# Re-splitting the softmax denominator sums between GpSimd and VectorE, with the bias add, normalisation and denominator matmuls moved to match

A Trainium2 kernel in raw Bass, reviewed for correctness before it was run.

## The reference

~~~python
import numpy as np
import jax
import jax.numpy as jnp
def _softmax(x, axis=-1):
    return jax.nn.softmax(x, axis=axis)
def _gelu(x):
    return jax.nn.gelu(x, approximate=True)
def _silu(x):
    return jax.nn.silu(x)
def _sigmoid(x):
    return jax.nn.sigmoid(x)
def _layernorm(x, axis=-1, eps=1e-5):
    m = jnp.mean(x, axis=axis, keepdims=True)
    v = jnp.var(x, axis=axis, keepdims=True)
    return (x - m) / jnp.sqrt(v + eps)
def _scatter_add(tgt, idx, src, axis=0):
    return tgt.at[idx].add(src)
def _segment_sum(src, seg, n):
    return jax.ops.segment_sum(src, seg, n)
kernel_name = 'mk_conv_preact_d2_conv_nchw768_15608b'
def setup_inputs(seed: int = 0):
    np.random.seed(seed)
    _w = jnp.asarray
    def _rec_inputs():
        import jax
        import jax.numpy as jnp
        _gk = jax.random.key(seed)
        x = -0.0001538 + 1 * jax.random.normal(jax.random.fold_in(_gk, 1), (8, 768, 32, 32), jnp.float32)
        return x
    x = _rec_inputs()
    def _L0_conv_setup():
        import jax, jax.numpy as jnp
        import numpy as np
        NUM_HEADS = 12
        key = jax.random.key(seed)
        k1, k2, k3 = jax.random.split(key, 3)
        B, C, H, W = (8, 768, 32, 32)
        x = jax.random.normal(k1, (B, C, H, W), dtype=jnp.float32)
        W_qkv = jax.random.normal(k2, (3 * C, C), dtype=jnp.float32) * C ** (-0.5)
        W_proj = jax.random.normal(k3, (C, C), dtype=jnp.float32) * C ** (-0.5)
        b_proj = jnp.zeros((C,), dtype=jnp.float32)
        return {'x': x, 'W_qkv': W_qkv, 'W_proj': W_proj, 'b_proj': b_proj}
    _L0_conv_all = _L0_conv_setup()
    _L0_conv_in = {k: v for k, v in _L0_conv_all.items() if k in ('W_qkv', 'W_proj', 'b_proj', )}
    del _L0_conv_all
    def _L1_conv_setup():
        import jax, jax.numpy as jnp
        from jax import lax
        import numpy as np
        H = W = 64
        SCALE = 64.0
        STRIDE = 16
        CHAN_PER_POS = 16
        KSIZE = 3
        SIGMA = 0.5
        BATCH = 16
        def _init_offset_grid():
            offs = []
            n = 3
            for ih in range(-n, n + 1):
                for iw in range(-n, n + 1):
                    if ih == 0 and iw == 0:
                        continue
                    offs.append([iw * STRIDE / SCALE, ih * STRIDE / SCALE])
            return np.array(offs, dtype=np.float32)
        def _displace(x, offset):
            B, C, h, w = x.shape
            F_off = offset.shape[0]
            bind = C // F_off
            off_px = offset * SCALE
            off_int = lax.stop_gradient(jnp.round(off_px))
            sub = off_px - off_int
            dx = jnp.repeat(off_int[:, 0].astype(jnp.int32), bind)
            dy = jnp.repeat(off_int[:, 1].astype(jnp.int32), bind)
            iy = jnp.arange(h)[None, :] - dy[:, None]
            ix = jnp.arange(w)[None, :] - dx[:, None]
            vy = (iy >= 0) & (iy < h)
            vx = (ix >= 0) & (ix < w)
            iyc = jnp.clip(iy, 0, h - 1)
            ixc = jnp.clip(ix, 0, w - 1)
            ch = jnp.arange(C)
            shifted = x[:, ch[:, None, None], iyc[:, :, None], ixc[:, None, :]]
            mask = (vy[:, :, None] & vx[:, None, :]).astype(x.dtype)
            shifted = shifted * mask[None]
            r = jnp.arange(KSIZE, dtype=x.dtype) - KSIZE // 2
            fx = r[None, :]
            fy = r[:, None]
            kx = fx[None] + sub[:, 0][:, None, None]
            ky = fy[None] + sub[:, 1][:, None, None]
            kern = jnp.exp(-(kx * kx + ky * ky) / (2.0 * SIGMA * SIGMA))
            kern = kern / kern.sum(axis=(1, 2), keepdims=True)
            kern_c = jnp.repeat(kern, bind, axis=0)
            out = lax.conv_general_dilated(shifted, kern_c[:, None, :, :], window_strides=(1, 1), padding='SAME', feature_group_count=C, dimension_numbers=('NCHW', 'OIHW', 'NCHW'))
            return out
        key = jax.random.key(seed)
        k1, k2 = jax.random.split(key)
        C = 48 * CHAN_PER_POS
        x = jax.random.normal(k1, (BATCH, C, H, W), dtype=jnp.float32)
        offset = jnp.asarray(_init_offset_grid()) + 0.01 * jax.random.normal(k2, (48, 2), dtype=jnp.float32)
        return {'x': x, 'offset': offset}
    _L1_conv_all = _L1_conv_setup()
    _L1_conv_in = {k: v for k, v in _L1_conv_all.items() if k in ('offset', )}
    del _L1_conv_all
    return {
        "x": x,
        "L0_conv_W_qkv": _L0_conv_in["W_qkv"],
        "L0_conv_W_proj": _L0_conv_in["W_proj"],
        "L0_conv_b_proj": _L0_conv_in["b_proj"],
        "L1_conv_offset": _L1_conv_in["offset"],
    }
def reference(x, L0_conv_W_qkv, L0_conv_W_proj, L0_conv_b_proj, L1_conv_offset):
    import jax
    import jax.numpy as jnp
    def _L0_conv_ref(x, W_qkv, W_proj, b_proj):
        import jax, jax.numpy as jnp
        import numpy as np
        NUM_HEADS = 12
        B, C, H, W = x.shape
        N = H * W
        nh = NUM_HEADS
        hd = C // nh
        scale = hd ** (-0.5)
        x_flat = jnp.swapaxes(x.reshape(B, C, N), 1, 2)
        qkv = x_flat @ W_qkv.T
        qkv = qkv.reshape(B, N, 3, nh, hd).transpose(2, 0, 3, 1, 4)
        q, k, v = (qkv[0], qkv[1], qkv[2])
        var_v = jnp.var(v, axis=-1, ddof=1, keepdims=True)
        var_k = jnp.var(k, axis=-1, ddof=1, keepdims=True)
        scores = var_v @ jnp.swapaxes(var_k, -2, -1) * scale
        attn = jax.nn.softmax(scores, axis=-1)
        out = attn @ v
        out = jnp.swapaxes(out, 1, 2).reshape(B, N, C)
        out = out @ W_proj.T + b_proj
        return jnp.swapaxes(out, 1, 2).reshape(B, C, H, W)
    def _L1_conv_ref(x, offset):
        import jax, jax.numpy as jnp
        from jax import lax
        import numpy as np
        H = W = 64
        SCALE = 64.0
        STRIDE = 16
        CHAN_PER_POS = 16
        KSIZE = 3
        SIGMA = 0.5
        BATCH = 16
        def _init_offset_grid():
            offs = []
            n = 3
            for ih in range(-n, n + 1):
                for iw in range(-n, n + 1):
                    if ih == 0 and iw == 0:
                        continue
                    offs.append([iw * STRIDE / SCALE, ih * STRIDE / SCALE])
            return np.array(offs, dtype=np.float32)
        def _displace(x, offset):
            B, C, h, w = x.shape
            F_off = offset.shape[0]
            bind = C // F_off
            off_px = offset * SCALE
            off_int = lax.stop_gradient(jnp.round(off_px))
            sub = off_px - off_int
            dx = jnp.repeat(off_int[:, 0].astype(jnp.int32), bind)
            dy = jnp.repeat(off_int[:, 1].astype(jnp.int32), bind)
            iy = jnp.arange(h)[None, :] - dy[:, None]
            ix = jnp.arange(w)[None, :] - dx[:, None]
            vy = (iy >= 0) & (iy < h)
            vx = (ix >= 0) & (ix < w)
            iyc = jnp.clip(iy, 0, h - 1)
            ixc = jnp.clip(ix, 0, w - 1)
            ch = jnp.arange(C)
            shifted = x[:, ch[:, None, None], iyc[:, :, None], ixc[:, None, :]]
            mask = (vy[:, :, None] & vx[:, None, :]).astype(x.dtype)
            shifted = shifted * mask[None]
            r = jnp.arange(KSIZE, dtype=x.dtype) - KSIZE // 2
            fx = r[None, :]
            fy = r[:, None]
            kx = fx[None] + sub[:, 0][:, None, None]
            ky = fy[None] + sub[:, 1][:, None, None]
            kern = jnp.exp(-(kx * kx + ky * ky) / (2.0 * SIGMA * SIGMA))
            kern = kern / kern.sum(axis=(1, 2), keepdims=True)
            kern_c = jnp.repeat(kern, bind, axis=0)
            out = lax.conv_general_dilated(shifted, kern_c[:, None, :, :], window_strides=(1, 1), padding='SAME', feature_group_count=C, dimension_numbers=('NCHW', 'OIHW', 'NCHW'))
            return out
        return _displace(x, offset)
    def _gn(v, G=32, eps=1e-5):
        B_, C_, H_, W_ = v.shape
        g = v.reshape(B_, G, C_ // G, H_, W_)
        m = jnp.mean(g, axis=(2, 3, 4), keepdims=True)
        s = jnp.var(g, axis=(2, 3, 4), keepdims=True)
        return ((g - m) / jnp.sqrt(s + eps)).reshape(v.shape)
    def _ln_c(v, eps=1e-6):
        m = jnp.mean(v, axis=1, keepdims=True)
        s = jnp.var(v, axis=1, keepdims=True)
        return (v - m) / jnp.sqrt(s + eps)
    def _ln_t(v, eps=1e-5):
        m = jnp.mean(v, axis=-1, keepdims=True)
        s = jnp.var(v, axis=-1, keepdims=True)
        return (v - m) / jnp.sqrt(s + eps)
    def _to_tokens(v):
        B_, C_, H_, W_ = v.shape
        return v.reshape(B_, C_, H_ * W_).transpose(0, 2, 1)
    def _from_tokens(t, like):
        B_, C_, H_, W_ = like.shape
        return t.transpose(0, 2, 1).reshape(B_, C_, H_, W_)
    x = x + _L0_conv_ref(_gn(x), L0_conv_W_qkv, L0_conv_W_proj, L0_conv_b_proj)
    x = x + _L1_conv_ref(_gn(x), L1_conv_offset)
    return x
_drawn_inputs = setup_inputs
def setup_inputs(seed=0):
    import zlib
    import numpy as np
    out = dict(_drawn_inputs(seed))
    spreads = {'L0_conv_b_proj': (0.0, 0.1)}
    factors = {}
    for name, (base, spread) in spreads.items():
        noise = np.random.default_rng([zlib.crc32(name.encode()), seed]).standard_normal(out[name].shape)
        drawn = base * np.exp(spread * noise) if base else spread * noise
        out[name] = jnp.asarray(drawn.astype(out[name].dtype))
    for name, factor in factors.items():
        out[name] = (out[name] * factor).astype(out[name].dtype)
    return out
~~~

## The kernel before

This version passed the check below.

Parts that the change does not touch are left out, as marked.

~~~python
from contextlib import ExitStack
import concourse.bass as bass
from concourse import mybir
F32 = mybir.dt.float32
F16 = mybir.dt.float16
I32 = mybir.dt.int32
ALU = mybir.AluOpType
ACT = mybir.ActivationFunctionType
AX_X = mybir.AxisListType.X
ABSMAX = bass.bass_isa.ReduceOp.absmax
P = 128
def gn_attention_displace(nc, x, w_qkv, w_proj, b_proj, offset, out):
    B, C, H, W = x.shape
    N = H * W
    CT = C // P
    MT = N // P
    HALF = 512
    NH = 12
    HD = C // NH
    NP = NH // 2
    G = 32
    GC = C // G
    F = offset.shape[0]
    FC = C // F
    FPT = P // FC
    MARGIN = H * W + W
    ROW = N + 2 * MARGIN
    EPS = 1e-5
    KV = 2 * C
    CH = KV // HALF
    HPC = HALF // HD
    RING = 8
    H_UP = 64.0
    W_TOP = 16384.0
    V_DOWN = 2.0 ** -19
    RND = 12582912.0
    NT = NP * MT * 2
    PU = 2 * CT
    KU = CH * MT
    x_t = x.rearrange("b (t p) h w -> b p t (h w)", p=P)
    out_t = out.rearrange("b (t p) h w -> b p t (h w)", p=P)
    def scratch(name, shape, dt=F32):
        return nc.dram_tensor(name, shape, dt, kind="Internal").ap()
# ... lines 44 to 49 left out
    with ctx:
        def sb(name, shape, dt=F32):
            return ctx.enter_context(nc.sbuf_tensor(name, shape, dt))
        def sem(name):
            return ctx.enter_context(nc.semaphore(name))
# ... lines 55 to 58 left out
        o_sp = ox[:, 0:CT * N].bitcast(F16).rearrange("p (t s n) -> p t s n", t=CT, s=2)
        x1 = ox[:, CT * N:2 * CT * N].rearrange("p (t n) -> p t n", t=CT)
        vx = sb("vx", [P, CT * N])
        v_sb = vx[:, :].rearrange("p (m c) -> p m c", m=MT)
# ... lines 63 to 78 left out
        ones = sb("ones", [P, P])
        bias = sb("bias", [P, CT])
        taps = sb("taps", [P, CT, 2, 3])
        mask = sb("mask", [P, CT, W])
# ... lines 83 to 85 left out
        def small(parts, *shape):
# ... lines 87 to 91 left out
            if len(shape) == 2:
                v = v.rearrange("p (a b) -> p a b", b=shape[1])
            return v
        offc = small(P, CT, 2)
        offi = small(P, CT, 2)
# ... lines 97 to 128 left out
        ps = ctx.enter_context(nc.psum_tensor("ps", [P, 8, HALF], F32))
# ... lines 130 to 135 left out
        KH = ((0, 4), (4, NH))
# ... lines 137 to 181 left out
        s_coef = sem("s_coef")
        s_exp = sem("s_exp")
        s_pv = sem("s_pv")
        s_acc = sem("s_acc")
        s_accp = sem("s_accp")
        s_d = sem("s_d")
        s_dsb = sem("s_dsb")
        s_dt = sem("s_dt")
        s_rt = sem("s_rt")
        s_rrow = sem("s_rrow")
        s_r = sem("s_r")
        s_on = sem("s_on")
        s_ohi = sem("s_ohi")
        s_olo = sem("s_olo")
        s_x1in = sem("s_x1in")
        s_xb = sem("s_xb")
        s_pj = sem("s_pj")
        s_x1 = sem("s_x1")
        s_gn = sem("s_gn")
        s_gst = [sem(f"s_gst{i}") for i in range(2)]
        s_sh = [sem(f"s_sh{i}") for i in range(3)]
        s_msk = sem("s_msk")
        s_tap = sem("s_tap")
        s_pch = sem("s_pch")
        s_fin = sem("s_fin")
        s_out = sem("s_out")
        s_held_sp, s_held_pool, s_held_dve = sem("s_held_sp"), sem("s_held_pool"), sem("s_held_dve")
        block = ctx.enter_context(nc.Block())
        def hold(eng, s):
            eng.sem_inc(s, 1)
        def run(eng, first, body, last):
            first()
            with eng.Fori(0, B - 1) as b:
                body(b)
            last(B - 1)
        POOL_M = 5
        DVE_ADDS = [(s, m) for m in range(1, MT) for s in (0, 1) if not (s == 1 and m >= POOL_M)]
        NDA = len(DVE_ADDS)
        NPA = MT - POOL_M - 1
        def add_index(s, m):
            if s == 1 and m >= POOL_M:
                return True, max(m, POOL_M + 1) - POOL_M - 1
            return False, DVE_ADDS.index((s, max(m, 1)))
        WU = (KV // P + CT) * CT // 3
        def w_unit(u):
            if u < KV // P * CT // 3:
                r, k = divmod(u, CT)
                return wkv, scale[:, 0:1], wkv_nat, k, r
            r, k = divmod(u - KV // P * CT // 3, CT)
            return wp, scale[:, 1:2], wp_nat, k, r
        PCH = 4 * CT
        ACH = 5 * CH
        def group_stats_dma(sp, k, b):
            sp.wait_ge(s_stat[k], b + 1)
            sp.dma_start(cs_rows[k].rearrange("(t p) s -> p t s", p=P), mv[k][:, :, :]).then_inc(s_cs[k], 16)
            sp.wait_ge(s_cs[k], b * 16 + 16)
            sp.dma_start(gin[k][:, :, :], cs_rows[k].rearrange("(g c) s -> g c s", c=GC)).then_inc(s_gin[k], 16)
            sp.wait_ge(s_gout[k], b + 1)
            sp.dma_start(gs_rows[k].rearrange("(g c) s -> g c s", c=GC), gout[k][:, :, :]).then_inc(s_gs[k], 16)
            sp.wait_ge(s_gs[k], b * 16 + 16)
            sp.dma_start(rb[k][:, :, :], gs_rows[k].rearrange("(t p) s -> p t s", p=P)).then_inc(s_rb[k], 16)
        GCH = 6
        def group_stats_dve(dve, k, b, up):
            n = [0]
            def link(ins):
                n[0] += 1
                ins.then_inc(s_gch[k], 1)
                dve.wait_ge(s_gch[k], b * GCH + n[0])
            mean, var = gin[k][:, :, 0], gin[k][:, :, 1]
            g = gs[k]
            dve.wait_ge(s_gin[k], b * 16 + 16)
            link(nc.vector.tensor_reduce(g[:, 0:1], mean, AX_X, ALU.add))
            link(nc.vector.tensor_scalar(g[:, 1:2], g[:, 0:1], 1.0 / GC, None, ALU.mult))
            link(nc.vector.tensor_scalar(gd[k][:, :], mean, g[:, 1:2], None, ALU.subtract))
            link(nc.vector.tensor_tensor(gq[k][:, :], gd[k][:, :], gd[k][:, :], ALU.mult))
            link(nc.vector.tensor_tensor(gd[k][:, :], gq[k][:, :], var, ALU.add))
            link(nc.vector.tensor_reduce(g[:, 2:3], gd[k][:, :], AX_X, ALU.add))
            assert n[0] == GCH
            nc.vector.tensor_scalar(g[:, 3:4], g[:, 2:3], 1.0 / GC, EPS, ALU.mult, ALU.add).then_inc(s_gvar[k], 1)
            dve.wait_ge(s_pow[k], b + 1)
            nc.vector.tensor_scalar(gout[k][:, :, 0], gd[k][:, :], 0.0, g[:, 4:5], ALU.mult, ALU.add)
            nc.vector.tensor_scalar(g[:, 5:6], g[:, 1:2], g[:, 4:5], -1.0, ALU.mult, ALU.mult).then_inc(s_gvar[k], 1)
            dve.wait_ge(s_gvar[k], b * 3 + 2)
            nc.vector.tensor_scalar(gout[k][:, :, 1], gd[k][:, :], 0.0, g[:, 5:6], ALU.mult, ALU.add).then_inc(s_gvar[k], 1)
            dve.wait_ge(s_gvar[k], b * 3 + 3)
            nc.vector.tensor_scalar(gout[k][:, :, :], gout[k][:, :, :], up, None, ALU.mult).then_inc(s_gout[k], 1)
        def group_pow(pool, k, b):
            pool.wait_ge(s_gvar[k], b * 3 + 1)
            nc.gpsimd.tensor_tensor(gs[k][:, 4:5], gs[k][:, 3:4], mhalf[:, :], ALU.pow).then_inc(s_pow[k], 1)
        @block.sync
        def _(sp):
            starts_v = []
            def chain_b(b):
                for t in range(CT):
                    sp.dma_start(x1[:, t, :], x_t[b, :, t, :]).then_inc(s_x1in, 16)
                for p in range(NP):
                    for h in (2 * p + 4, 2 * p + 5):
# ... lines 279 to 292 left out
            def shift_in(b, t):
                sp.wait_ge(s_gst[t % 2], b * 48 + 16 * (t // 2 + 1))
                hold(sp, s_held_sp)
                if t >= 3:
                    sp.wait_ge(s_pch, b * PCH + 4 * (t - 3) + 2)
                hold(sp, s_held_sp)
                for f in range(FPT):
                    sp.dma_start(sh_t[t % 3][f * FC:(f + 1) * FC, :],
                                 shift_rows[t * P + f * FC:t * P + (f + 1) * FC,
                                            bass.ds(start_of(t * FPT + f), N)]).then_inc(s_sh[t % 3], 16)
            def start_of(f):
                return sp.value_load(starts_i[0:1, f:f + 1], min_val=0, max_val=2 * MARGIN)
            def layer1(b):
                group_stats_dma(sp, "y", b)
                for t in range(CT + 3):
# ... lines 308 to 312 left out
                    if t >= 3:
                        sp.wait_ge(s_fin, b * CT + t - 1)
                        hold(sp, s_held_sp)
                        sp.dma_start(out_t[b, :, t - 3, :], x1[:, t - 3, :]).then_inc(s_out, 16)
                sp.wait_ge(s_out, b * CT * 16 + CT * 16)
                hold(sp, s_held_sp)
            def first():
                sp.dma_start(wkv_nat[:, 0:CT, :], w_qkv[2 * C:3 * C, :].rearrange("(r p) c -> p r c", p=P)).then_inc(s_wkv_in, 16)
                sp.dma_start(wkv_nat[:, CT:2 * CT, :], w_qkv[C:2 * C, :].rearrange("(r p) c -> p r c", p=P)).then_inc(s_wkv_in, 16)
                sp.dma_start(wp_nat, w_proj.rearrange("(r p) c -> p r c", p=P)).then_inc(s_wp_in, 16)
                sp.dma_start(bias[:, :], b_proj.rearrange("(t p) -> p t", p=P), allow_slow_non_contiguous=True).then_inc(s_small_in, 16)
                sp.dma_start(offr[0:1, :, :], offset.rearrange("(a f) s -> a f s", a=1)).then_inc(s_small_in, 16)
                for t in range(CT):
                    for f in range(FPT):
                        n = t * FPT + f
                        sp.dma_start(offc[f * FC:(f + 1) * FC, t, :],
                                     offset[n:n + 1, :].broadcast_to((FC, 2))).then_inc(s_small_in, 16)
                sp.wait_ge(s_zeros, 1)
                for t in range(CT):
                    for at_ in (0, MARGIN + N):
                        sp.dma_start(shift_rows[t * P:(t + 1) * P, at_:at_ + MARGIN], zeros).then_inc(s_pads, 16)
                group_stats_dma(sp, "x", 0)
                sp.wait_ge(s_starts, 1)
                sp.wait_ge(s_pads, 2 * CT * 16)
            def body(b):
                chain_b(b)
                group_stats_dma(sp, "x", b + 1)
                layer1(b)
            def last(b):
                chain_b(b)
                layer1(b)
            run(sp, first, body, last)
        @block.gpsimd
        def _(pool):
            def make_h(b):
                group_pow(pool, "x", b)
                pool.wait_ge(s_rb["x"], b * 16 + 16)
                hold(pool, s_held_pool)
                for t in range(CT):
                    nc.gpsimd.tensor_scalar(x_in[:, t, :], x_in[:, t, :], rb["x"][:, t, 0:1], rb["x"][:, t, 1:2],
                                            ALU.mult, ALU.add).then_inc(s_hf, 1)
            def phase_b(b):
                pool.wait_ge(s_x1in, b * CT * 16 + CT * 16)
                hold(pool, s_held_pool)
                for t in range(CT):
                    nc.gpsimd.tensor_scalar(x1[:, t, :], x1[:, t, :], 1.0, bias[:, t:t + 1],
                                            ALU.mult, ALU.add).then_inc(s_xb, 1)
                for p in range(NP):
                    for m in range(POOL_M + 1, MT):
                        i = p * 2 * MT + 2 * m + 1
                        pool.wait_ge(s_exp, b * NT + i + 1)
                        n = m - POOL_M
                        if n == 1:
                            if p:
                                pool.wait_ge(s_d, b * NP + p)
                            one = ring[:, (i - 2) % RING, :]
                        else:
                            pool.wait_ge(s_accp, (b * NP + p) * NPA + n - 1)
                            one = acc_pool
                        nc.gpsimd.tensor_tensor(acc_pool, one, ring[:, i % RING, :], ALU.add).then_inc(s_accp, 1)
                    if p > 1:
                        o_first(b, p - 2)
            def o_first(b, p):
                pool.wait_ge(s_on, b * NP + p + 1)
                hold(pool, s_held_pool)
                nc.gpsimd.tensor_copy(o_sp[:, p, 0, :], r_sb).then_inc(s_ohi, 1)
            def layer1(b):
                group_pow(pool, "y", b)
                pool.wait_ge(s_rb["y"], b * 16 + 16)
                hold(pool, s_held_pool)
                for t in range(CT):
                    if t >= 2:
                        pool.wait_ge(s_gst[t % 2], b * 48 + 16 * (t // 2))
                        hold(pool, s_held_pool)
                    nc.gpsimd.tensor_scalar(gn_t[t % 2], x1[:, t, :], rb["y"][:, t, 0:1], rb["y"][:, t, 1:2],
                                            ALU.mult, ALU.add).then_inc(s_gn, 1)
            def first():
                nc.gpsimd.memset(zeros, 0.0).then_inc(s_zeros, 1)
                nc.gpsimd.memset(mhalf[:, :], -0.5).then_inc(s_const, 1)
                nc.gpsimd.memset(ones[:, :], 1.0).then_inc(s_const, 1)
                nc.gpsimd.memset(ident[:, :], 0.0).then_inc(s_ident, 1)
                nc.gpsimd.iota(cols, pattern=[[1, W]], base=0, channel_multiplier=0,
                               allow_small_or_imprecise_dtypes=True).then_inc(s_const, 1)
                pool.wait_ge(s_ident, 1)
                nc.gpsimd.affine_select(out=ident[:, :], in_=ident[:, :], compare_op=ALU.not_equal, fill=1.0,
                                        base=0, pattern=[[-1, P]], channel_multiplier=1).then_inc(s_ident, 1)
                pool.wait_ge(s_wmax, 4)
                nc.gpsimd.partition_all_reduce(wmax_all, wmax, P, ABSMAX).then_inc(s_wall, 1)
                pool.wait_ge(s_const, 3)
                make_h(0)
            def body(b):
                phase_b(b)
                make_h(b + 1)
                layer1(b)
            def last(b):
                phase_b(b)
                layer1(b)
            run(pool, first, body, last)
        @block.scalar
        def _(act):
            def make_h(b, room_free):
                for t in range(CT):
                    act.wait_ge(s_hf, b * CT + t + 1)
                    if t == 0 and room_free is not None:
                        act.wait_ge(s_ohi, room_free)
                        act.wait_ge(s_olo, room_free)
# ... lines 419 to 422 left out
            def phase_a(b, layer1_b):
                for u in range(KU):
# ... lines 425 to 430 left out
                    if u == 18:
# ... lines 432 to 436 left out
                        for h in range(4):
                            act.dma_start(a_sb[:, h, :], a_rows[h:h + 1, :].broadcast_to((P, N))).then_inc(s_a[h], 16)
                    if layer1_b is not None and u >= 5 and (u - 5) % 3 == 0 and (u - 5) // 3 < CT:
                        middle_tap(layer1_b, (u - 5) // 3)
            def last_o(b):
# ... lines 442 to 450 left out
            def phase_b(b):
                act.wait_ge(s_fin, b * CT + 1)
                for p in range(NP):
                    for m in range(MT):
                        for s in (0, 1):
                            h = 2 * p + s
                            i = (p * MT + m) * 2 + s
                            if s == 0 and m == 0 and p in (0, 2):
                                act.wait_ge(s_coef, b * 2 + p // 2 + 1)
                            if m == 0:
                                act.wait_ge(s_a[h % 4], b * 48 + 16 * (h // 4 + 1))
                            if i >= RING:
# ... lines 463 to 466 left out
                                if by_pool:
                                    act.wait_ge(s_accp, (b * NP + pj) * NPA + n + 1)
                                else:
                                    act.wait_ge(s_acc, (b * NP + pj) * NDA + n + 1)
                            nc.scalar.activation(ring[:, i % RING, :], a_sb[:, h % 4, :], ACT.Exp,
# ... lines 472 to 498 left out
        def _(dve):
# ... lines 500 to 502 left out
            def channel_aggregate(k, b):
                dve.wait_ge(s_bst[k], b * PU + PU)
                hold(dve, s_held_dve)
                for t in range(CT):
                    ins = nc.vector.bn_aggr(mv[k][:, t, :], bst[k][:, t, :, :].rearrange("p j s -> p (j s)"))
# ... lines 508 to 515 left out
            def phase_a(b, layer1_b):
                n = [0]
                def link(ins, hold=True):
                    n[0] += 1
                    ins.then_inc(s_ach, 1)
                    if hold:
                        dve.wait_ge(s_ach, b * ACH + n[0])
                for u in range(KU):
# ... lines 524 to 528 left out
                    if m == MT - 1:
# ... lines 530 to 532 left out
                        link(nc.vector.tensor_tensor(sq[:, :, :], dm[:, :, :], dm[:, :, :], ALU.mult))
                        link(nc.vector.tensor_tensor(dm[:, :, :], st[:, :, :, 2], st[:, :, :, 5], ALU.add))
                        link(nc.vector.tensor_scalar(sq[:, :, :], sq[:, :, :], HD / 4.0, None, ALU.mult))
                        link(nc.vector.tensor_tensor(dst, sq[:, :, :], dm[:, :, :], ALU.add))
                    if u == 2 * MT - 1:
                        nc.vector.tensor_scalar(av[:, :, :], m2[:, 0:NH, :], var_f[:, 0:1], None, ALU.mult).then_inc(s_av, 1)
# ... lines 539 to 541 left out
                    if u == 21:
                        k_scales(b, 0)
                    if layer1_b is not None and 5 <= u < 5 + 3 * CT:
                        layer1_part(layer1_b, (u - 5) // 3, (u - 5) % 3)
                k_partition_max(1)
                assert n[0] == ACH
            def k_partition_max(part):
                h0, h1 = KH[part]
                nc.vector.tensor_reduce(kmx[:, h0:h1], m2[:, NH + h0:NH + h1, :], AX_X, ALU.max).then_inc(s_kmx, 1)
            def k_max(b, part):
                h0, h1 = KH[part]
                dve.wait_ge(s_ktp, b * 2 + part + 1)
                nc.vector.tensor_reduce(kmx1[0:h1 - h0, :], ps_kt[0:h1 - h0, :], AX_X, ALU.max).then_inc(s_kch, 1)
                dve.wait_ge(s_kch, b * 4 + 2 * part + 1)
                nc.vector.tensor_scalar(kdiag[0:h1 - h0, 0:h1 - h0], ident[0:h1 - h0, 0:h1 - h0], kmx1[0:h1 - h0, 0:1],
# ... lines 557 to 566 left out
            def layer1_part(b, t, part):
                sh = sh_t[t % 3].rearrange("p (y x) -> p y x", x=W)
                tp = tap_t[t % 2].rearrange("p (y x) -> p y x", x=W)
                xt = x1[:, t, :].rearrange("p (y x) -> p y x", x=W)
                ky, kx = taps[:, t, 1, :], taps[:, t, 0, :]
                base = b * PCH + 4 * t
                def link(n, out_, in_, k):
                    nc.vector.scalar_tensor_tensor(out_, in_, k, out_, ALU.mult, ALU.add).then_inc(s_pch, 1)
                    dve.wait_ge(s_pch, base + n)
                if part == 0:
                    dve.wait_ge(s_sh[t % 3], b * 256 + 128 * (t // 3 + 1))
                    nc.vector.tensor_tensor(sh, sh, mask[:, t:t + 1, :].broadcast_to((P, H, W)), ALU.mult).then_inc(s_msk, 1)
                elif part == 1:
                    dve.wait_ge(s_tap, b * CT + t + 1)
                    link(1, tp[:, 1:H, :], sh[:, 0:H - 1, :], ky[:, 0:1])
                    link(2, tp[:, 0:H - 1, :], sh[:, 1:H, :], ky[:, 2:3])
                else:
                    link(3, xt, tp, kx[:, 1:2])
                    link(4, xt[:, :, 1:W], tp[:, :, 0:W - 1], kx[:, 0:1])
                    nc.vector.scalar_tensor_tensor(xt[:, :, 0:W - 1], tp[:, :, 1:W], kx[:, 2:3], xt[:, :, 0:W - 1],
                                                   ALU.mult, ALU.add).then_inc(s_fin, 1)
            def d_copy(b, p):
                dve.wait_ge(s_d, b * NP + p + 1)
                if p:
                    dve.wait_ge(s_dt, b * NP * 32 + 32 * p)
                nc.vector.tensor_copy(d_sb.rearrange("p (a n) -> p a n", a=2), ps[:, 4:6, :]).then_inc(s_dsb, 1)
            def d_reciprocal(b, p):
                dve.wait_ge(s_dt, b * NP * 32 + 32 * (p + 1))
                nc.vector.reciprocal(dt_sb[:, :], dt_sb[:, :]).then_inc(s_rt, 1)
            def o_normalise(b, p):
                dve.wait_ge(s_r, b * NP * 32 + 32 * (p + 1))
                r2 = r_sb.rearrange("p (a n) -> p a n", a=2)
                k = o_bank[p % 3][0]
                nc.vector.tensor_tensor(r2, ps[:, k:k + 2, :], r2, ALU.mult).then_inc(s_on, 1)
            def o_second(b, p):
                dve.wait_ge(s_ohi, b * NP + p + 1)
                nc.vector.tensor_tensor(o_sp[:, p, 1, :], r_sb, o_sp[:, p, 0, :], ALU.subtract).then_inc(s_olo, 1)
            def phase_b(b):
                for p in range(NP):
                    done = (b * NP + p) * NDA
                    for n, (s, m) in enumerate(DVE_ADDS):
                        i = (p * MT + m) * 2 + s
                        dve.wait_ge(s_exp, b * NT + i + 1)
                        if m == 1:
                            if p and s == 0:
                                dve.wait_ge(s_d, b * NP + p)
                            one = ring[:, (i - 2) % RING, :]
                        else:
                            dve.wait_ge(s_acc, done + add_index(s, m - 1)[1] + 1)
                            one = acc[s]
                        nc.vector.tensor_tensor(acc[s], one, ring[:, i % RING, :], ALU.add).then_inc(s_acc, 1)
                        if p == 0 and (s, m) == (0, 3):
                            k_max(b, 1)
                        if p == 0 and (s, m) == (0, 6):
                            k_scales(b, 1)
                        if p and (s, m) == (0, 2):
                            d_copy(b, p - 1)
                        if p > 1 and (s, m) == (0, 4):
                            o_normalise(b, p - 2)
                        if p > 1 and (s, m) == (0, 6):
                            o_second(b, p - 2)
                        if p and (s, m) == (0, 7):
                            d_reciprocal(b, p - 1)
            def group_end(b, with_next):
                d_copy(b, NP - 1)
                o_normalise(b, NP - 2)
                o_second(b, NP - 2)
                d_reciprocal(b, NP - 1)
                if with_next:
                    x_stats(b + 1, range(0, 6))
                    channel_aggregate("x", b + 1)
                o_normalise(b, NP - 1)
                o_second(b, NP - 1)
                for u in range(PU):
                    t, j = divmod(u, 2)
                    if u == 2 and with_next:
                        group_stats_dve(dve, "x", b + 1, H_UP)
                    dve.wait_ge(s_pj, b * PU + u + 1)
                    if u == 0:
                        dve.wait_ge(s_xb, b * CT + CT)
                    cut = x1[:, t, j * HALF:(j + 1) * HALF]
                    nc.vector.scalar_tensor_tensor(cut, ps[:, work_bank[u % 4], :], proj_f[:, 0:1], cut,
                                                   ALU.mult, ALU.add).then_inc(s_x1, 1)
                    if with_next and 4 <= u < 4 + CT:
                        h_second(b + 1, u - 4)
                    dve.wait_ge(s_x1, b * PU + u + 1)
                    channel_stats("y", t, (j,), x1)
                channel_aggregate("y", b)
            def first():
                n = [0]
                def link(ins):
                    n[0] += 1
                    ins.then_inc(s_set, 1)
                    dve.wait_ge(s_set, n[0])
                dve.wait_ge(s_wkv_in, 32)
                nc.vector.tensor_reduce(wmax[:, 0:1], ox[:, 0:KV // P * C], AX_X, ALU.max).then_inc(s_wmax, 1)
                nc.vector.tensor_reduce(wmax[:, 1:2], ox[:, 0:KV // P * C], AX_X, ALU.min).then_inc(s_wmax, 1)
                dve.wait_ge(s_wp_in, 16)
                nc.vector.tensor_reduce(wmax[:, 2:3], ring_flat[:, 0:CT * C], AX_X, ALU.max).then_inc(s_wmax, 1)
                nc.vector.tensor_reduce(wmax[:, 3:4], ring_flat[:, 0:CT * C], AX_X, ALU.min).then_inc(s_wmax, 1)
                x_stats(0, range(CT))
                channel_aggregate("x", 0)
                dve.wait_ge(s_wall, 1)
                link(nc.vector.tensor_tensor(scale[:, :], wmax_all[:, 0:4:2], wmax_all[:, 1:4:2], ALU.max))
                link(nc.vector.tensor_scalar(inv[:, :], scale[:, :], 1e-30, 1.0 / W_TOP, ALU.max, ALU.mult))
                link(nc.vector.tensor_scalar(var_f[:, :], inv[:, 0:1], inv[:, 0:1], 1.0 / ((HD - 1) * H_UP * H_UP), ALU.mult, ALU.mult))
                link(nc.vector.tensor_scalar(var_f8[:, :], var_f[:, :], float(HD) ** -0.5, None, ALU.mult))
# ... lines 674 to 677 left out
                link(nc.vector.tensor_scalar(offc, offc, 64.0, 4096.0, ALU.mult, ALU.min))
                link(nc.vector.tensor_scalar(offc, offc, -4096.0, None, ALU.max))
                link(nc.vector.tensor_scalar(offi, offc, RND, None, ALU.add))
                link(nc.vector.tensor_scalar(offi, offi, RND, None, ALU.subtract))
                link(nc.vector.tensor_tensor(offc, offc, offi, ALU.subtract))
                for j in range(3):
                    link(nc.vector.tensor_scalar(taps[:, :, :, j], offc, float(j - 1), None, ALU.add))
                nc.vector.tensor_tensor(taps[:, :, :, :], taps[:, :, :, :], taps[:, :, :, :], ALU.mult).then_inc(s_sub, 1)
                dve.wait_ge(s_tapexp, 1)
                for t in range(CT):
                    link(nc.vector.tensor_reduce(tsum[:, t, :], taps[:, t, :, :], AX_X, ALU.add))
                link(nc.vector.reciprocal(tsum, tsum))
                for j in range(3):
# ... lines 691 to 695 left out
                link(nc.vector.tensor_scalar(offr, offr, 64.0, 4096.0, ALU.mult, ALU.min))
                link(nc.vector.tensor_scalar(offr, offr, -4096.0, None, ALU.max))
                link(nc.vector.tensor_scalar(offr2, offr, RND, None, ALU.add))
                link(nc.vector.tensor_scalar(offr2, offr2, RND, None, ALU.subtract))
                link(nc.vector.tensor_scalar(offr2, offr2, float(-W), float(W), ALU.max, ALU.min))
                link(nc.vector.tensor_scalar(starts, offr2[:, :, 1], float(-W), float(MARGIN), ALU.mult, ALU.add))
                link(nc.vector.tensor_tensor(starts, starts, offr2[:, :, 0], ALU.subtract))
                nc.vector.tensor_copy(starts_i[:, :], starts).then_inc(s_starts, 1)
# ... lines 704 to 714 left out
            def body(b):
                phase_b(b)
                group_end(b, True)
                group_stats_dve(dve, "y", b, 1.0)
                phase_a(b + 1, b)
            def last(b):
                phase_b(b)
                group_end(b, False)
                group_stats_dve(dve, "y", b, 1.0)
                for t in range(CT):
# ... lines 725 to 728 left out
        def _(pe):
            def phase_a(b, room_free):
                for u in range(KU):
                    c, m = divmod(u, MT)
                    if u >= 4:
                        pe.wait_ge(s_bn, b * KU + u - 3)
                        if u - 4 < 2 * MT:
                            pe.wait_ge(s_vev, b * 2 * MT + u - 3)
                    else:
                        room_free()
                    for k in range(CT):
                        if u == 0:
                            pe.wait_ge(s_hlo, b * CT + k + 1)
                        for n, (hp, wpart) in enumerate(((0, 0), (0, 1), (1, 0))):
                            last = nc.tensor.matmul(ps[:, work_bank[u % 4], :], h_sp[:, k, hp, m * P:(m + 1) * P],
                                                    wkv[wpart][:, k, c * HALF:(c + 1) * HALF],
                                                    start=(k == 0 and n == 0), stop=(k == CT - 1 and n == 2))
                    last.then_inc(s_kv, 1)
                    if u == 18:
# ... lines 748 to 751 left out
                        k_spread(b, 0)
            def k_transpose(b, part):
                h0, h1 = KH[part]
                pe.wait_ge(s_kmx, b * 2 + part + 1)
                nc.tensor.transpose(ps_kt[0:h1 - h0, :], kmx[:, h0:h1], ident[:, :]).then_inc(s_ktp, 1)
            def k_spread(b, part):
                n = KH[part][1] - KH[part][0]
                pe.wait_ge(s_kdiag, b * 2 + part + 1)
                nc.tensor.matmul(ps_km[:, 0:n], ones[0:n, :], kdiag[0:n, 0:n], start=True, stop=True).then_inc(s_kmp, 1)
            def denominators(b, p):
                pe.wait_ge(s_acc, (b * NP + p + 1) * NDA)
                pe.wait_ge(s_accp, (b * NP + p + 1) * NPA)
                if p:
                    pe.wait_ge(s_dsb, b * NP + p)
                for j in (0, 1):
                    cut = slice(j * HALF, (j + 1) * HALF)
                    nc.tensor.matmul(ps[0:HD, d_bank[j], :], ones[:, 0:HD], acc[0][:, cut], start=True, stop=True)
                    nc.tensor.matmul(ps[HD:P, d_bank[j], :], ones[:, 0:HD], acc[1][:, cut], start=True, stop=False)
                    last = nc.tensor.matmul(ps[HD:P, d_bank[j], :], ones[:, 0:HD], acc_pool[:, cut], start=False, stop=True)
                last.then_inc(s_d, 1)
            def phase_b(b):
                for p in range(NP):
                    for m in range(MT):
                        i = (p * MT + m) * 2
                        pe.wait_ge(s_exp, b * NT + i + 2)
                        if m == 0 and p >= 3:
                            pe.wait_ge(s_on, b * NP + p - 2)
                        for j in (0, 1):
                            for s in (0, 1):
                                last = nc.tensor.matmul(
                                    ps[s * HD:(s + 1) * HD, o_bank[p % 3][j], :],
                                    v_sb[:, m, (2 * p + s) * HD:(2 * p + s + 1) * HD],
                                    ring[:, (i + s) % RING, j * HALF:(j + 1) * HALF],
                                    start=(m == 0), stop=(m == MT - 1))
                        last.then_inc(s_pv, 1)
                        if p and m == 0:
                            denominators(b, p - 1)
                        if p == 0 and m == 2:
                            k_transpose(b, 1)
                        if p == 0 and m == 4:
                            k_spread(b, 1)
                denominators(b, NP - 1)
            def project(b, u, ks):
                t, j = divmod(u, 2)
                for k in ks:
                    for n, (wpart, op) in enumerate(((0, 0), (1, 0), (0, 1))):
                        last = nc.tensor.matmul(ps[:, work_bank[u % 4], :], wp[wpart][:, k, t * P:(t + 1) * P],
                                                o_sp[:, k, op, j * HALF:(j + 1) * HALF],
                                                start=(k == 0 and n == 0), stop=(k == CT - 1 and n == 2))
                if k == CT - 1:
                    last.then_inc(s_pj, 1)
            def phase_c(b):
                pe.wait_ge(s_olo, b * NP + NP - 2)
                for u in range(4):
                    if u == 2:
                        pe.wait_ge(s_dsb, b * NP + NP)
                    project(b, u, range(CT - 2))
                pe.wait_ge(s_olo, b * NP + NP - 1)
                for u in range(4):
                    project(b, u, [CT - 2])
                pe.wait_ge(s_olo, b * NP + NP)
                for u in range(4):
                    project(b, u, [CT - 1])
                for u in range(4, PU):
                    pe.wait_ge(s_x1, b * PU + u - 3)
                    project(b, u, range(CT))
            def first():
                pe.wait_ge(s_ident, 2)
                pe.wait_ge(s_wkv_in, 32)
                pe.wait_ge(s_wp_in, 16)
                for u in range(WU):
# ... lines 823 to 839 left out
_INS = ["x", "L0_conv_W_qkv", "L0_conv_W_proj", "L0_conv_b_proj", "L1_conv_offset"]
def kernel(**inputs):
    import numpy as np
    import concourse.bacc as bacc
    from concourse.bass_utils import run_bass_kernel_spmd
    nc = bacc.Bacc("TRN2", target_bir_lowering=False, num_devices=1)
    arrays, args = {}, []
    for name in _INS:
        a = np.ascontiguousarray(inputs[name])
        arrays[f"in_{name}"] = a
        args.append(nc.dram_tensor(f"in_{name}", a.shape, mybir.dt.from_np(a.dtype), kind="ExternalInput").ap())
    y = nc.dram_tensor("out", inputs["x"].shape, F32, kind="ExternalOutput").ap()
    gn_attention_displace(nc, *args, y)
    r = run_bass_kernel_spmd(nc, [arrays], core_ids=[0])
    return r.results[0]["out"]
~~~

## The change

The odd head of each pair had its first row tiles summed on VectorE and its last ones on GpSimd. The change gives GpSimd tiles 0 to 3 and VectorE tiles 4 to 7, so that GpSimd's partial sum is finished long before the pair ends. The bias add on `x1` is spread over the first three pairs so that it no longer delays GpSimd's sums. The denominator matmuls move one row tile later, and `o_second` moves to the start of the next pair, so that PE and VectorE wait less for other engines.

~~~diff
--- before.py
+++ after.py
@@ -213,16 +213,16 @@
             first()
             with eng.Fori(0, B - 1) as b:
                 body(b)
             last(B - 1)
-        POOL_M = 5
-        DVE_ADDS = [(s, m) for m in range(1, MT) for s in (0, 1) if not (s == 1 and m >= POOL_M)]
+        POOL_M = 4
+        DVE_ADDS = [(s, m) for m in range(1, MT) for s in (0, 1) if s == 0 or m > POOL_M]
         NDA = len(DVE_ADDS)
-        NPA = MT - POOL_M - 1
+        NPA = POOL_M - 1
         def add_index(s, m):
-            if s == 1 and m >= POOL_M:
-                return True, max(m, POOL_M + 1) - POOL_M - 1
-            return False, DVE_ADDS.index((s, max(m, 1)))
+            if s == 1 and m < POOL_M:
+                return True, max(m, 1) - 1
+            return False, DVE_ADDS.index((s, max(m, POOL_M + 1 if s else 1)))
         WU = (KV // P + CT) * CT // 3
         def w_unit(u):
             if u < KV // P * CT // 3:
                 r, k = divmod(u, CT)
@@ -351,18 +351,13 @@
                 for t in range(CT):
                     nc.gpsimd.tensor_scalar(x_in[:, t, :], x_in[:, t, :], rb["x"][:, t, 0:1], rb["x"][:, t, 1:2],
                                             ALU.mult, ALU.add).then_inc(s_hf, 1)
             def phase_b(b):
-                pool.wait_ge(s_x1in, b * CT * 16 + CT * 16)
-                hold(pool, s_held_pool)
-                for t in range(CT):
-                    nc.gpsimd.tensor_scalar(x1[:, t, :], x1[:, t, :], 1.0, bias[:, t:t + 1],
-                                            ALU.mult, ALU.add).then_inc(s_xb, 1)
                 for p in range(NP):
-                    for m in range(POOL_M + 1, MT):
+                    for m in range(1, POOL_M):
                         i = p * 2 * MT + 2 * m + 1
                         pool.wait_ge(s_exp, b * NT + i + 1)
-                        n = m - POOL_M
+                        n = m
                         if n == 1:
                             if p:
                                 pool.wait_ge(s_d, b * NP + p)
                             one = ring[:, (i - 2) % RING, :]
@@ -371,8 +366,15 @@
                             one = acc_pool
                         nc.gpsimd.tensor_tensor(acc_pool, one, ring[:, i % RING, :], ALU.add).then_inc(s_accp, 1)
                     if p > 1:
                         o_first(b, p - 2)
+                    if p == 0:
+                        pool.wait_ge(s_x1in, b * CT * 16 + CT * 16)
+                    if p < 3:
+                        hold(pool, s_held_pool)
+                        for t in (2 * p, 2 * p + 1):
+                            nc.gpsimd.tensor_scalar(x1[:, t, :], x1[:, t, :], 1.0, bias[:, t:t + 1],
+                                                    ALU.mult, ALU.add).then_inc(s_xb, 1)
             def o_first(b, p):
                 pool.wait_ge(s_on, b * NP + p + 1)
                 hold(pool, s_held_pool)
                 nc.gpsimd.tensor_copy(o_sp[:, p, 0, :], r_sb).then_inc(s_ohi, 1)
@@ -606,9 +608,9 @@
                     done = (b * NP + p) * NDA
                     for n, (s, m) in enumerate(DVE_ADDS):
                         i = (p * MT + m) * 2 + s
                         dve.wait_ge(s_exp, b * NT + i + 1)
-                        if m == 1:
+                        if m == (POOL_M + 1 if s else 1):
                             if p and s == 0:
                                 dve.wait_ge(s_d, b * NP + p)
                             one = ring[:, (i - 2) % RING, :]
                         else:
@@ -622,13 +624,14 @@
                         if p and (s, m) == (0, 2):
                             d_copy(b, p - 1)
                         if p > 1 and (s, m) == (0, 4):
                             o_normalise(b, p - 2)
-                        if p > 1 and (s, m) == (0, 6):
-                            o_second(b, p - 2)
-                        if p and (s, m) == (0, 7):
+                        if p and (s, m) == (0, 6):
                             d_reciprocal(b, p - 1)
+                        if p > 2 and (s, m) == (0, 1):
+                            o_second(b, p - 3)
             def group_end(b, with_next):
+                o_second(b, NP - 3)
                 d_copy(b, NP - 1)
                 o_normalise(b, NP - 2)
                 o_second(b, NP - 2)
                 d_reciprocal(b, NP - 1)
@@ -783,9 +786,9 @@
                                     v_sb[:, m, (2 * p + s) * HD:(2 * p + s + 1) * HD],
                                     ring[:, (i + s) % RING, j * HALF:(j + 1) * HALF],
                                     start=(m == 0), stop=(m == MT - 1))
                         last.then_inc(s_pv, 1)
-                        if p and m == 0:
+                        if p and m == 1:
                             denominators(b, p - 1)
                         if p == 0 and m == 2:
                             k_transpose(b, 1)
                         if p == 0 and m == 4:
~~~

## The check

The check is the build for the chip, then a run in the instruction-level simulator with its race detector on. The run must end, and the outputs must be finite and agree with the reference within bounds. The ways it can end:

A. it passes
B. a data race: two accesses to the same memory (SBUF, PSUM or DRAM) that nothing orders, a PSUM bank conflict among them
C. a semaphore race: a wait that different increments can meet, or an increment or clear that is not ordered with a wait and can change what the wait sees
D. deadlock or hang: instructions wait on each other for ever, whether the build finds the cycle, the simulator stops, or the run times out
E. NaN or inf turns up in an output or on the way
F. wrong values: finite, but they differ from the reference by more than the check allows
G. a read of memory that was never written or still holds another tile's data, or an access out of bounds
H. the build refuses the kernel: no space, an operand or instruction that the hardware rules do not allow, or a check of the builder such as low-precision accumulation
I. the chip stops the program with an error

## The review, before the run

**Counts.** With `POOL_M = 4` and `MT = 8`, `DVE_ADDS` is (0,1) (0,2) (0,3) (0,4) (0,5) (1,5) (0,6) (1,6) (0,7) (1,7), so `NDA` is 10. GpSimd does m = 1, 2, 3, so `NPA` is 3. Both producers increment exactly that often per pair, and `denominators` waits for those multiples.

**Ring reuse.** `add_index(1, m)` gives 0, 0, 1, 2 on GpSimd for m = 0..3. It gives DVE positions 5, 5, 7, 9 for m = 4..7. (1,5) reads tiles 4 and 5, so releasing tile 4 on position 5 is right. GpSimd's first add reads tiles 0 and 1. Safe.

**acc[1].** (1,5) has no `s_d` wait of its own, but DVE passed `dve.wait_ge(s_d, b * NP + p)` at (0,1) of the same pair. (1,6) and (1,7) wait for positions 5 and 7. Safe.

**Denominators at m == 1.** PE needs exps up to (p,1,1). Their ring slots held tiles 4 and 5 of pair p-1, so nothing depends on `s_d` of this trip. No cycle.

**r_sb chain.** `o_second` covers pairs 0, 1, 2 inside the loop, then 3, 4, 5 in `group_end`, once each. `o_second(p-3)` at (0,1) precedes `o_normalise(p-2)` at (0,4), so the next reciprocal load can be released in time. GpSimd's `o_first(p-3)` comes at the end of its previous pair, so `s_ohi` arrives. SP stays in its chain longer, but the coefficient rows for pair p+3 only need DVE to reach (0,1) of pair p+2. No deadlock found.

**Bias.** Two tiles in each of three pairs give six `s_xb` increments, which match `b * CT + CT`. `s_x1in` is waited for and held before the first of them. Safe.

**PSUM.** `d_copy` follows the same `s_d`, and `denominators` still waits for `s_dsb`. The `k_transpose`/`k_spread` results are consumed before pair 0's adds finish. Safe.

**Least trust: the first write of `acc_pool` in pair 0.** For p = 0 there is no `s_d` wait. Before, the first GpSimd add was m = 6, i = 13. Exps from i = 8 on wait for their ring slot to be released, including by the PV matmuls. That put PE past all of phase A before GpSimd wrote. Now the first add is m = 1, i = 3, and exps 0 to 7 reuse no slot.

Those exps wait only for `s_fin`, `s_coef` and `s_a`. The last `s_fin` of a trip comes from `layer1_part` at u = 22, and `s_coef` part 0 comes from u = 21. PE's u = 23 matmuls still read `h_sp[:, k, hp, 7*128:8*128]` in every k and both halves. DVE's own accumulators are safe, because DVE presumably waits on `s_kv` for u = 23 before phase B. GpSimd has no such wait. The dropped leading `s_x1in` wait would not have ordered PE either.

This matters if `acc_pool` shares bytes with `h_sp`. The definitions are left out, but the budget points that way. `ox` 48, `vx` 24, the fp16 weights 54, ring 32, `a_sb` 16 and `h_sp` 24 KiB make 198 KiB of the roughly 208 usable (Trainium skill, SBUF page). `acc` x2, `acc_pool`, `d_sb` and `r_sb` need 20 KiB more.

They are used as bare views, and `make_h` makes ACT wait for `s_ohi`/`s_olo` as `room_free` before it writes h. That fits these five living inside `h_sp`'s 24 KiB. The ring itself would share with the layer-1 buffers, which is what the `s_fin` wait protects. Then GpSimd's write and PE's u = 23 read are unordered. Timing probably keeps the values right, but a race detector would report the pair.

What could save it is a separate `acc_pool`, or an omitted ACT wait on `s_kv` through u = 23.

**Numerics.** Only the summation order changes. No uninitialised read was found.

Chances: A 0.37, B 0.53, C 0.02, D 0.03, E 0.01, F 0.02, G 0.01, H 0.01, I 0.00.
Forecast: B.

## The result

The version failed with a data race.

~~~text
RaceCondition: Single-core race (core 0)
WRITE(h_sp) without proper synchronization with prior op READ(h_sp) which is PE instruction #515, but this WRITE is only synchronized with PE instructions through #507.
Prior Instruction I-6036 :  PE Matmult out=[dt.float32@ps_set+2048:[[4096, 128], [1, 512]]] in=[dt.float16@wkv_lo_set+4096:[[9216, 128], [1, 512]], dt.float16@h_sp_set+4864:[[12288, 128], [1, 128]]] start_tensor_calc=False stop_tensor_calc=False tile_size=(128, 128) tile_position=(0, 0) 
Current Instruction I-1881 :  PL TensorTensor wait:S[s_exp]>=R[Pool_tmp_1878] out=[dt.float32@h_sp_set+2048:[[6144, 128], [1, 1024]]] in=[dt.float32@ring_set+1024:[[8192, 128], [1, 1024]], dt.float32@ring_set+3072:[[8192, 128], [1, 1024]]] op=AluOpType.add  update:S[s_accp]++1
~~~

## The repair

A later version passed the same check. Against the failing version:

~~~diff
--- before.py
+++ after.py
@@ -346,18 +346,19 @@
         def _(pool):
             def make_h(b):
                 group_pow(pool, "x", b)
                 pool.wait_ge(s_rb["x"], b * 16 + 16)
                 hold(pool, s_held_pool)
                 for t in range(CT):
                     nc.gpsimd.tensor_scalar(x_in[:, t, :], x_in[:, t, :], rb["x"][:, t, 0:1], rb["x"][:, t, 1:2],
                                             ALU.mult, ALU.add).then_inc(s_hf, 1)
             def phase_b(b):
+                pool.wait_ge(s_kv, b * KU + KU)
                 for p in range(NP):
                     for m in range(1, POOL_M):
                         i = p * 2 * MT + 2 * m + 1
                         pool.wait_ge(s_exp, b * NT + i + 1)
                         n = m
                         if n == 1:
                             if p:
                                 pool.wait_ge(s_d, b * NP + p)
                             one = ring[:, (i - 2) % RING, :]
~~~

## Why

**The fault.** GpSimd's first add of a batch now overwrites part of `h_sp` while PE may still be reading it in phase A.

The message shows that `acc_pool` lives inside `h_sp`. The GpSimd write goes to `h_sp_set+2048` in fp32 elements, 1024 long, which is fp16 elements 4096 to 6143. `h_sp` has 12288 fp16 elements per partition, or 2048 for each `k`. So `acc_pool` covers exactly k = 2, both halves, all row tiles.

**The two instructions.** The write reads `ring_set+1024` and `ring_set+3072`, slots 1 and 3. That is `i = 3`, `m = 1`, and with only an `s_exp` wait printed it fits p = 0.

The read is at 4864 = 2·2048 + 0·1024 + 6·128, so k = 2, hp = 0, m = 6. Its weight offset is 4096 = 2·1536 + 2·512, so c = 2. Hence u = 2·8 + 6 = 22. It uses `wkv_lo` with hp 0, so n = 1, and it is the eighth of the 18 matmuls of that unit. If each matmul counts once, #508 opens u = 22 and #507 is the last matmul of u = 21.

A later phase A would come after one full phase A (24·18 = 432 matmuls) and one phase B (6·8·4 = 192). That is 624, more than 515, so this is the phase A of batch 0.

**Why only through #507.** The add waits for `b * NT + i + 1`, which is 4 exps at b = 0. Exps 0 to 3 are below `RING`, so they skip the `if i >= RING:` waits. They still wait for `s_coef`, and part 0 appears to come from `k_scales(b, 0)` at `if u == 21:`, whose body is left out; the message's #507 agrees with that. The `s_fin` wait adds nothing newer here, which fits a phase A without `layer1_part` (`layer1_b is not None`). GpSimd therefore knows of PE's work up to u = 21. The k = 2 reads of u = 22 and u = 23 are unordered against its write.

**Why the earlier version passed.** Its first GpSimd add was m = 6, i = 13, which needs 14 exps. ACT runs them in order, and exp 8 waits for the release of slot 0, which includes `s_acc`. `add_index(0, 0)` names DVE's first add, and DVE makes it only after its own phase A. That phase A ends with `k_partition_max(1)`, which takes in the last key unit. The order was a by-product of the ring reuse. Giving GpSimd tiles 0 to 3, with its first add at m = 1, removed it.

**The repair.** Its one added line is `pool.wait_ge(s_kv, b * KU + KU)`, ahead of the loop over `p`. PE raises `s_kv` on the last matmul of each unit, 24 per batch. `b * 24 + 24` therefore means that every `h_sp` read of that batch's phase A has finished, u = 22 and 23 included. It is a real order on the completing instruction, so it cures the fault and does not merely silence the check. It closes no cycle, because PE's phase A of batch b needs nothing from GpSimd's phase B of batch b. The repaired version passed with nothing else altered. The moved bias add, the shift of `denominators` to m == 1 and the new place of `o_second` all stayed.

**Not settled.** The run stopped at its first report. In later batches `layer1_part` at u = 22 may carry the order one unit further. u = 23 would still be open there, but no run shows it. Whether the values would have come out wrong is not shown either.

## On a chip

It could do harm: the Trainium skill's architecture overview calls unsynchronised access by two engines to the same memory a real hazard, and here GpSimd's partial sums can replace normalised input that PE still has to multiply in the key units u = 22 and 23, which would give wrong key variances. Whether the write ever arrives early enough depends on how fast PE finishes those units against four exps and the work before them, and nothing shown measures that.

## The review in hindsight

The review was right. The deciding step was to ask what the first GpSimd add of pair 0 had inherited from its old place: i = 13 went through the ring's release waits, while i = 3 reuses no slot. It then inferred the overlay in `h_sp` from the memory budget and from `make_h` waiting on `room_free`, and the message confirms it for `acc_pool`.

One detail was too narrow. It took the `s_fin` of u = 22 as the latest thing known of PE and named only the u = 23 matmuls. Batch 0 has no `layer1_part` in its phase A, as `layer1_b is not None` allows, so the newest order came from `s_coef` at u = 21 and the reported read is in u = 22. The review had written that u = 21 origin down but did not carry it to batch 0. "in every k and both halves" is right about what PE reads; the message adds that only k = 2 shares bytes with `acc_pool`.

## What to carry to other kernels

When work moves earlier in an engine's stream, list every order its old place gave it for free, and check which of those survive. A wait on a later item of a ring carries the ring's release waits with it; a wait on one of the first `RING` items does not. For a buffer laid over another, find the last reader of the old contents on every engine and name the semaphore that tells the new writer that the reader has finished. Do this for the first trip too, where optional work that happens to add order may be absent.
